# A change to a kernel

A Trainium2 kernel in raw Bass. Each change is traced through the code before it is run; then its result is given, and at the end why.

## The inputs

From the reference program:

~~~python
kernel_name = 'mk_gnn_resnorm_d2_gnn_r16_66db2a'
~~~

The reference program's inputs, by name, type and shape:

~~~text
x: float32 [3125, 256]
src: int32 [100000]
dst: int32 [100000]
edge_type_4: int32 [100000]
L0_gnn_W: float32 [256, 256]
L1_gnn_weights: float32 [4, 4, 256, 256]
L1_gnn_roots: float32 [4, 256, 256]
L1_gnn_biases: float32 [4, 256]
L1_gnn_ln_gamma: float32 [4, 256]
L1_gnn_ln_beta: float32 [4, 256]
~~~

## The kernel

This version passes the check below. Parts that the changes do not touch are left out, as marked.

~~~python
import concourse.bass as bass
from concourse import mybir
from contextlib import ExitStack
# ... lines 4 to 9 stand in the diff
    N, D = x.shape
    E = src.shape[0]
    L, R = weights.shape[0], weights.shape[1]
    P = 128
    NW = -(-N // P)
    TAIL = N - (NW - 1) * P
    NPAD = NW * P
    KT = D // P
    EP = 125
    EC = E // EP
    assert EP * EC == E
    KH, H = 2, 4
    K = 7
    assert KH * (H - 1) < K <= KH * H
    NDE = E * K // NW
    NT = (E - NDE + NW * (P - 1)) // P
    NT += NT % 2
    DT = (NDE + NW * H * (P - 1)) // P
    DT += (NT + DT) % 2
    NTA = NT + DT
    NB = NW * (1 + H)
# ... lines 31 to 41 stand in the diff
    FEW = 4
    DA = 5
    NOWHERE = 2 * AW
    assert NOWHERE + AW <= 6 * 512
    done_at = [(j + 1) * NT // NW for j in range(NW)]
    NPS = 4
# ... lines 48 to 55 left out
    CW = 5
# ... lines 57 to 63 left out
    count_dram = nc.dram_tensor("count_blocks", (ND, P, AW), f32, kind="Internal").ap()
    ctx = ExitStack()
    with ctx:
        def sb(name, shape, dt=f32):
            return ctx.enter_context(nc.sbuf_tensor(name, shape, dt))
        def sem(name):
            return ctx.enter_context(nc.semaphore(name))
        ident = sb("ident", [P, P])
        ones = sb("ones", [P, P])
# ... lines 73 to 79 stand in the diff
        weight = sb("weight", [P, NT])
        win_i = sb("win_i", [1, NT], i32)
# ... lines 82 to 108 stand in the diff
        gamma_sb = sb("gamma_sb", [P, D])
        beta_sb = sb("beta_sb", [P, D])
        xt = sb("xt", [P, 3, D])
        hout = sb("hout", [P, CW, R * D])
        eps_col = sb("eps_col", [P, 1])
        wstats = sb("wstats", [P, 6])
        wmv = sb("wmv", [P, 2])
# ... lines 116 to 130 stand in the diff
        slots = [msg[:, k, :] for k in range(MSGS)] + [hout[:, CW - 1, k * D:(k + 1) * D]
                                                       for k in range(RING - MSGS)]
        y_win, e_win, x_win = (hout[:, 3, k * D:(k + 1) * D] for k in range(3))
        at = [0]
        def tmp(cols, dt=f32):
# ... lines 136 to 140 left out
        hits = (src_i.bitcast(f16)[:, 0:EC], src_i.bitcast(f16)[:, EC:2 * EC],
# ... lines 142 to 153 left out
        val_a, val_b = record[:, :, 0], record[:, :, 1]
        row = pos.bitcast(i32)
        d_lo, rel_win, pos_hi, pos_lo = tmp(EX), tmp(EX), tmp(EC), tmp(EX)
        rw_flat = tmp(SU * R * NW // 2, f16)
        s_hi, d_place = rw_flat[:, 0:EC], rw_flat[:, EC:2 * EC]
        rw_hot = rw_flat.rearrange("p (b s n) -> p b s n", b=2, s=SB)
        assert at[0] <= 12800
# ... lines 161 to 174 stand in the diff
        begun_ge = flat[0:ND, 2 * NTA + NT:2 * NTA + NT + DT]
        a_i, b_i, c_i, e_i = (msg[:, 4 * k:4 * k + 4, :].rearrange("p a b -> p (a b)")[:, 0:NTA]
                              .bitcast(i32) for k in range(4))
        pairs = [flat[:, k * (P * R + P * KH) // 2:(k + 1) * (P * R + P * KH) // 2].bitcast(f16)
# ... lines 179 to 183 left out
        def small(p, cols, dt=f32, slot=0):
# ... lines 185 to 194 left out
        ident16 = small(NB, NB // 2 + 1, f16)[:, 0:NB]
        ident512 = small(NB, NB // 2 + 1, f16)[:, 0:NB]
        one_col = small(EP, NB, f16)[:, 0:2 * NB - 1]
        tot_col = small(NB, 1)
# ... lines 199 to 204 stand in the diff
        n_tiles = small(P, NB, slot=2)
        d_size = small(P, ND, slot=2)
# ... lines 207 to 210 left out
        size_key = sb("size_key", [P, NW])
        place = sb("place", [P, NW])
        order = sb("order", [P, NW])
# ... lines 214 to 220 left out
        pair_a, pair_b = (msg[:, 4 * k:4 * k + 3, :].rearrange("p a b -> p (a b)")[:, 0:NW * NW]
# ... lines 222 to 228 left out
        psum = ctx.enter_context(nc.psum_tensor("psum", [P, 8 * 512], f32))
        banks = [psum[:, i * 512:(i + 1) * 512] for i in range(8)]
        assert 2 * AW <= 6 * 512 and EC // 2 <= 512
# ... lines 232 to 239 stand in the diff
        w0_ps = (banks[2], banks[3], banks[4])
        sa_ps, sb_ps, cnt_ps, misc_ps, inv_ps = banks[0:2], banks[2:4], banks[4], banks[5], banks[6]
# ... lines 242 to 250 left out
        s_tot = sem("s_tot")
        s_base = sem("s_base")
# ... lines 253 to 269 left out
        s_msg = [sem(f"s_msg{k}") for k in range(RING)]
        s_em = sem("s_em")
        s_mm = sem("s_mm")
        s_acc = sem("s_acc")
# ... lines 274 to 278 left out
        s_ab = sem("s_ab")
        s_sq = sem("s_sq")
# ... lines 281 to 287 stand in the diff
        s_xn = sem("s_xn")
        s_xc = sem("s_xc")
# ... lines 290 to 296 left out
        s_fin = sem("s_fin")
# ... lines 298 to 313 left out
        s_free = sem("s_free")
        s_weight = sem("s_weight")
# ... lines 316 to 322 stand in the diff
        s_out = sem("s_out")
        MM0 = BODY
        ACC0 = NPS
        BUF = 2
# ... lines 327 to 332 stand in the diff
        def window_at(eng, j):
            return nc.values_load_multi_w_load_instructions(
                order_i[0:1, bass.ds(j, 1)], engines=[eng], min_val=0, max_val=NW - 1,
                skip_runtime_bounds_check_because="a window's number is below NW")[1][0]
# ... lines 337 to 344 left out
        def apart(eng):
            eng.sem_inc(s_apart, 1)
        @block.sync
        def _(sp):
            for lst, at_ in ((src, src_i), (dst, dst_i), (etype, typ_i)):
                sp.dma_start(at_, lst.rearrange("(p t) -> p t", p=EP)).then_inc(s_edges, 16)
# ... lines 351 to 355 left out
            sp.dma_start(w0_sb[:, :, :], w0.rearrange("(k p) o -> p k o", p=P)).then_inc(s_w0, 16)
# ... lines 357 to 364 left out
            def load_root(l):
# ... lines 366 to 368 left out
                sp.dma_start(bias_sb[:, :], biases[bass.ds(l, 1), :]).then_inc(s_root, 16)
# ... lines 370 to 377 left out
            x1_view = x1_dram.rearrange("(w p) d -> w p d", p=P)
            h_views = [h.rearrange("(r w p) o -> w p r o", r=R, p=P) for h in h_tables]
            for b in range(2):
                sp.wait_ge(s_scat[b], EC // SU * (16 * SS))
            sp.wait_ge(s_sorted, 1)
            sp.dma_start(placed, placed_rows).then_inc(s_back, 16)
            with sp.Fori(0, NC) as c:
                for j in range(CW):
                    sp.wait_ge(s_h0, c * CW + (j + 1))
                    sp.dma_start(h0_view[bass.ds(c * CW + j, 1), :, :]
                                 .rearrange("w p o -> (w p) o"),
                                 hout[:, j, 0:D]).then_inc(s_hw[j], 16)
# ... lines 390 to 394 left out
            def load_cache(q):
                for i in range(K):
                    c = nc.values_load_multi_w_load_instructions(
                        top_i[0:1, i:i + 1], engines=[mybir.EngineType.SP], min_val=0,
                        max_val=NW - 1,
# ... lines 400 to 409 stand in the diff
            for b in range(ND):
# ... lines 411 to 417 stand in the diff
                    load_cache(q)
                    sp.wait_ge(s_hm, q * NW)
                    if q < L:
                        load_weights(q)
# ... lines 422 to 431 stand in the diff
                        sp.wait_ge(s_xn, j + 1)
                        sp.dma_start(x1_view[bass.ds(v, 1), :, :]
                                     .rearrange("w p d -> (w p) d"),
                                     x_win).then_inc(s_x1w, 16)
                    sp.wait_ge(s_half_out, j * 2 + 2 * (q * NW + 1))
                    sp.dma_start(h_views[(q + 1) % 2][bass.ds(v, 1), :, :, :]
                                 .rearrange("w p r o -> (w p) r o"),
                                 hout[:, 0, :].rearrange("p (r o) -> p r o", r=R)
                                 ).then_inc(s_hs, 16)
                def refill(used, j):
# ... lines 442 to 461 stand in the diff
                w0_, w1 = c * CW, min((c + 1) * CW, NW - 1)
# ... lines 463 to 467 left out
        def _(pool):
# ... lines 469 to 476 left out
            pool.memset(before[:, :], 1.0).then_inc(s_pool, 1)
# ... lines 478 to 485 left out
            pool.memset(flat[:, 0:2 * NTA], 0.0).then_inc(s_clear, 1)
# ... lines 487 to 498 left out
            def gather(q, table, rows):
# ... lines 500 to 505 left out
                for t in range(NT):
                    n = q * NT + t
                    if n >= RING:
                        pool.wait_ge(s_mm, MM0 + n + 1 - RING)
# ... lines 510 to 512 left out
                    ).then_inc(s_msg[n % RING], 16)
            pool.wait_ge(s_h0, NW)
            pool.memset(acc, 0.0).then_inc(s_acc, ACC0)
# ... lines 516 to 519 left out
        def _(pe):
            pe.wait_ge(s_const, 1)
            pe.sem_inc(s_hmm, BUF)
# ... lines 523 to 529 left out
            def multiply_window(w):
# ... lines 531 to 533 left out
                for k in range(KT):
                    mm = pe.matmul(w0_ps[s][:, 0:D], xt[:, s, k * P:(k + 1) * P],
                                   w0_sb[:, k, :], start=(k == 0), stop=(k == KT - 1))
                mm.then_inc(s_hmm, 1)
            def column_counts(w, n, first):
                k = first + w
                pe.wait_ge(s_hit, k + 1)
                for h in range(2):
                    mm = pe.matmul(col_ps[0:n, h, :], one_col[:, NB - 1 - w:NB - 1 - w + n],
                                   in_halves(hits[k % HITS])[:, h, :],
                                   start=(w == 0), stop=(w == n - 1))
                mm.then_inc(s_counted, 1)
# ... lines 546 to 554 stand in the diff
                    transpose_window(w + 1)
                multiply_window(w)
            def count_edges():
                for w in range(NW):
                    column_counts(w, NW, 0)
                pe.wait_ge(s_tot, 1)
                to_all_rows(NW, 256)
                pe.wait_ge(s_x, 32)
# ... lines 563 to 568 stand in the diff
                    column_counts(w, NB, NW)
                    if w % 10 == 9:
# ... lines 571 to 577 stand in the diff
                to = rank_ps[w % 2]
# ... lines 579 to 581 left out
                for h in range(2):
# ... lines 583 to 586 left out
                    mm = pe.matmul(to[0:EP, h, :], ident16[:, w:w + 1].to_broadcast([NB, EP]),
                                   in_halves(first_lo)[:, h, :], start=False, stop=True)
                mm.then_inc(s_counted, 1)
# ... lines 590 to 596 left out
            def window_product(q, n, h, k):
                if h == 0 and k == 0:
                    pe.wait_ge(s_xe, n + (ONE0 + 1))
                    pe.wait_ge(s_w, (q + 1) * (16 * KT))
                mm = pe.matmul(win_ps[h][:, :], xt[:, 0, k * P:(k + 1) * P],
                               w_sb[:, k, 2 * h:2 * h + 2, :].rearrange("p r o -> p (r o)"),
                               start=(k == 0), stop=(k == KT - 1))
                if k == KT - 1:
                    mm.then_inc(s_half, 1)
# ... lines 606 to 614 left out
            def window_work(q, work):
                first = 15 if q else 11
                for j in range(NW):
# ... lines 618 to 623 left out
                    for k in range(KT):
                        put(work, NT if j == NW - 2 else at0 + 7 + 2 * KT + k,
                            lambda n=n, k=k: window_root(q, n, k))
# ... lines 627 to 646 stand in the diff
                if q > 0:
                    pe.wait_ge(s_ev, q * NW + ONE0)
                work = {}
                if q < L:
# ... lines 651 to 654 left out
                for t in range(NT):
                    n = q * NT + t
                    run(work, t)
# ... lines 658 to 664 stand in the diff
                        run(work, late)
            pe.sem_inc(s_mm, MM0)
# ... lines 667 to 679 left out
            for ps, n in sums:
                mm = pe.matmul(ps[:, 0:n], zeros16[0:EP, 0:P], zeros16[0:EP, 0:n],
                               start=True, stop=False)
            mm.then_inc(s_sort_mm, SORT0)
# ... lines 684 to 697 left out
            for ps, n in sums:
                mm = pe.matmul(ps[:, 0:n], zeros16[0:EP, 0:P], zeros16[0:EP, 0:n],
                               start=False, stop=True)
            mm.then_inc(s_sorted, 1)
# ... lines 702 to 710 left out
            def build_counts():
# ... lines 712 to 714 left out
                for t in range(DT):
# ... lines 716 to 726 left out
                    if t:
                        pe.wait_ge(s_free, after & 127)
                        for c in range(KH):
                            mm = end_set(shut + c * R * P if c else shut)
# ... lines 731 to 741 left out
                for c in range(KH):
                    mm = end_set((ND - 1) % 2 * AW + c * R * P)
# ... lines 744 to 749 left out
        def _(act):
# ... lines 751 to 754 left out
            act.sem_inc(s_hs, 16)
            act.sem_inc(s_x1w, 16)
            act.sem_inc(s_hev, BUF)
            act.sem_inc(s_free, 2)
            def copy_transpose(c, j):
                act.wait_ge(s_tp, c * CW + (j + 1))
                act.wait_ge(s_hmm, c * CW + (BUF + j - 1))
                act.copy(xt[:, SLOT[j % CW], :], xt_ps[j % CW % 2][:, 0:D]).then_inc(s_xt, 1)
# ... lines 763 to 778 left out
            def window_exp(m):
                act.wait_ge(s_min, m + 1)
                act.activation(e_win, e_win, ACT.Exp).then_inc(s_exp, 1)
            def window_features(n, v):
                act.wait_ge(s_xn, n + 1)
                act.copy(cols(X, v * D, D), x_win).then_inc(s_xc, 1)
            def window_transposed(n):
                act.wait_ge(s_tw, n + 1)
                act.copy(xt[:, 0, :], win_t_ps[:, 0:D]).then_inc(s_xe, 1)
# ... lines 788 to 793 left out
            def window_root_out(n, v):
                act.wait_ge(s_hm, n + 1)
                act.copy(cols(acc, v * D, D), root_ps[:, 0:D]).then_inc(s_ev, 1)
            def final_sd(j):
                act.wait_ge(s_fin, j * NFIN + 4)
                act.activation(wsd[:, :], wmv[:, 1:2], ACT.Sqrt, bias=eps_col[:, :]
                               ).then_inc(s_fsd, 1)
            def flush_counts():
                for b in range(ND):
# ... lines 803 to 808 left out
                    else:
                        act.wait_ge(s_built, DT)
                    if b >= 2:
                        act.wait_ge(s_stored[b % 2], b // 2 * (16 * KH))
                    for k in range(KH):
                        bank = banks[b % 2 * KH + k]
                        c = act.copy(blocks[b % 2 * KH + k], bank)
                    c.then_inc(s_free, 1)
                for h in range(2):
# ... lines 818 to 831 stand in the diff
                    window_sd(n)
                    if j == NW - 1 and not last:
# ... lines 834 to 843 left out
            def serve_first():
# ... lines 845 to 860 left out
                for t0 in range(0, NT, HALF):
# ... lines 862 to 869 left out
                    for i, t in enumerate(tiles):
                        run(work, t)
                        if t >= BODY:
                            act.wait_ge(s_mm, MM0 + t + 1 - BODY)
# ... lines 874 to 924 left out
        def _(dve):
            steps = [0]
            def done(ins, more=0):
                steps[0] += 1
                ins.then_inc(s_dve, 1)
                dve.wait_ge(s_dve, more + steps[0])
# ... lines 931 to 952 left out
            by_window = (lambda a: a.rearrange("p (w v) -> p w v", v=1)
                         .to_broadcast([P, NW, NW]))
            over_windows = (lambda a: a.rearrange("p (w v) -> p w v", w=1)
# ... lines 956 to 959 left out
            def counted_columns(of, n, first):
# ... lines 961 to 965 left out
                dve.wait_ge(s_counted, first + n)
# ... lines 967 to 973 left out
            done(dve.tensor_scalar(ident512, ident16, float(LOW), None, ALU.mult))
            done(dve.memset(one_col, 0.0))
            done(dve.memset(one_col[:, NB - 1:NB], 1.0))
            counted_columns(s_hi, NW, 0)
# ... lines 978 to 996 stand in the diff
                                   accum_out=tot_d[0:EP, :]))
            dve.sem_inc(s_tot, 1)
            done(dve.tensor_scalar(hits[0], d_place, float(KH), 1.0, ALU.is_gt, ALU.add))
# ... lines 1000 to 1016 stand in the diff
                                   ALU.arith_shift_right))
# ... lines 1018 to 1125 left out
            def lane_part(b, t):
                dve.tensor_tensor(lane_hot[:, b, 0:SM, :], lanes(P, SM),
                                  spread(pos_lo, t, P, SM), ALU.is_equal).then_inc(s_lane, 1)
# ... lines 1129 to 1137 left out
            with dve.Fori(0, EC // SU) as i:
                for b in range(2):
                    t = i * SU + b * SB
                    for m in range(SM):
                        k, n = b * SB + m, b * SM + m
                        dve.wait_ge(s_sort_mm, i * SU + (SORT0 + k + 1 - SU))
                        dve.tensor_scalar(tile_hot[:, n, :], iota16[0:EP, :],
                                          pos_hi[:, bass.ds(t + m, 1)], None,
                                          ALU.is_equal).then_inc(s_hot, 1)
# ... lines 1147 to 1160 left out
            dve.scalar_tensor_tensor(dis[:, :], deg[:, :], 0.0, deg_s[:, :],
                                     ALU.is_gt, ALU.mult).then_inc(s_dis, 1)
# ... lines 1163 to 1170 left out
            def split_values(a, b, c, e):
                done(dve.tensor_scalar(c, b, 0, None, ALU.max))
                done(dve.tensor_scalar(c, c, 7, LOWBITS, ALU.bitwise_and,
                                       ALU.logical_shift_left))
                done(dve.tensor_scalar(e, a, 2, None, ALU.arith_shift_right))
                done(dve.tensor_tensor(c, e, c, ALU.bitwise_or))
# ... lines 1177 to 1194 stand in the diff
                a_s, b_s, c_s, e_s = (v[:, 0:NT] for v in (a_i, b_i, c_i, e_i))
                split_values(a_s, b_s, c_s, e_s)
# ... lines 1197 to 1203 left out
                dve.sem_inc(s_sparse, 1)
# ... lines 1205 to 1214 left out
            for t in range(DT):
# ... lines 1216 to 1219 left out
                dve.tensor_scalar(key_hot[t % OH], iota16[:, 0:R * P], d_key[:, t:t + 1], None,
                                  ALU.is_equal).then_inc(s_oh, 1)
# ... lines 1222 to 1234 left out
            def edge_matrix(q, t):
                n = q * NT + t
                dve.tensor_scalar(emat[:, n % BODY, :], iota[:, 0:P], node[:, t:t + 1],
                                  weight[:, t:t + 1], ALU.is_equal, ALU.mult).then_inc(s_em, 1)
            def add_tiles(q, work):
                for t in range(NT):
# ... lines 1241 to 1247 left out
                    dve.wait_ge(s_acc, ACC0 + n)
                    if q == 0:
                        if t not in early:
                            edge_weights(t, w)
                    elif t + HALF < NT:
# ... lines 1253 to 1259 stand in the diff
                    if at > NT:
                        work[at]()
            def first_work(n, v):
                def after(i):
                    dve.wait_ge(s_first, n * NFIRST + i)
                def scaled():
                    dve.wait_ge(s_acc, ACC0 + done_at[n])
# ... lines 1267 to 1285 left out
            def window_work(q, j, v):
# ... lines 1287 to 1294 left out
                def partial():
                    dve.wait_ge(s_acc, ACC0 + q * NT + done_at[j])
# ... lines 1297 to 1313 left out
                def negative():
                    after(4)
                    dve.tensor_scalar(e_win, y_win, 0.0, None, ALU.min).then_inc(s_min, 1)
# ... lines 1317 to 1329 left out
                def own(i):
                    dve.wait_ge(s_fin, j * NFIN + i)
                def sum_of_layers():
                    after(5)
# ... lines 1334 to 1341 stand in the diff
                    dve.bn_stats(var_in, x_win).then_inc(s_fin, 1)
                    own(3)
                    apart(dve)
                    dve.bn_aggr(wmv[:, :], var_in).then_inc(s_fin, 1)
                def final_inverse():
                    dve.wait_ge(s_fsd, j + 1)
                    dve.reciprocal(wrstd[:, :], wsd[:, :]).then_inc(s_fin, 1)
# ... lines 1349 to 1355 left out
            def dense_added(q, j):
                n, v = q * NW + j, window_at(mybir.EngineType.DVE, j)
                a = cols(acc, v * D, D)
                dve.wait_ge(s_used, (n + 1) * K)
                dve.wait_ge(s_acc, ACC0 + q * NT + done_at[j] - DA)
# ... lines 1361 to 1374 stand in the diff
                    v = window_at(mybir.EngineType.DVE, j)
# ... lines 1376 to 1381 stand in the diff
                    for i in after:
                        steps[done_at[j] + i] = ((lambda j=j: begun(j)) if i == 0 else
# ... lines 1384 to 1395 left out
def kernel(**inputs):
# ... lines 1397 to 1409 left out
    rows = -(-n // 128) * 128
    out = nc.dram_tensor("out_0_dram", (n, d), f32, kind="ExternalOutput").ap()
    h0_table = nc.dram_tensor("h0_table", (rows, d), f32, kind="Internal").ap()
    h_tables = [nc.dram_tensor(f"h_table{i}", (r * rows, d), f32, kind="Internal").ap()
                for i in range(2)]
    inv_dram = nc.dram_tensor("inv_dram", (r * rows // 128, 128), f32, kind="Internal").ap()
    x1_dram = nc.dram_tensor("x1_dram", (rows, d), f32, kind="Internal").ap()
# ... lines 1417 to 1421 left out
~~~

## The check

Each version is built for the chip and then run in the instruction-level simulator with its race detector on. The run must end, and the outputs must be finite and agree with the reference within bounds. A version can fail by a data race, a semaphore race, a deadlock, NaN or inf, wrong values, a read of memory that it has not written, or a refusal by the build. The simulator fills memory that was never written with NaN and refuses most reads of bytes that still belong to an earlier tile. The race detector takes semaphore waits and drains, with what follows from them, as order. Queue order serves between TensorE's matmuls and transposes, except in the row-tile case below; on another engine it does not order a compute instruction's write after an earlier compute instruction's read, whatever the distance. It also counts as data races, when nothing orders them, two engines on one PSUM bank and 32-partition quadrant, reads included; two matmuls from different row tiles of one tiling mode into one bank and quadrant; and two Pool instructions in which different Q7 cores both read or both write the same 16 partitions, the cores being counted from each operand's start partition. A wait on an engine's compute instruction covers its earlier compute instructions. Most reads of SBUF or PSUM bytes last written under another tensor's name are refused, padding included.

## Change 1, to the kernel above

~~~diff
--- before.py
+++ after.py
@@ -4,6 +4,7 @@
 def build_program(nc, x, src, dst, etype, w0, weights, roots, biases, gammas, betas, out,
                   h0_table, h_tables, inv_dram, x1_dram, placed_dram):
     f32, f16, i32 = mybir.dt.float32, mybir.dt.float16, mybir.dt.int32
+    f32r = mybir.dt.float32r
     ALU = mybir.AluOpType
     ACT = mybir.ActivationFunctionType
     AXX = mybir.AxisListType.X
@@ -31,11 +32,13 @@
     ND = NW * H
     HALF = 8
     BODY = 2 * HALF
+    MOST = 1 << 14
+    CAP = MOST - EC
+    HI_MASK = -(1 << 11)
     MSGS = 16
     RING = MSGS + 4
     WINS = 8
     AW = KH * R * P
-    AF = 4
     OH = 4
     HITS = 4
     FB = 22
@@ -73,7 +76,6 @@
         before = sb("before", [EP, EP])
         iota = sb("iota", [P, R * P])
         iota16 = sb("iota16", [P, NTA], f16)
-        g_src = sb("g_src", [P, NT], i32)
         g_rel = sb("g_rel", [P, NT], i32)
         node = sb("node", [P, NT])
         key = sb("key", [P, NT])
@@ -82,27 +84,36 @@
         order_i = sb("order_i", [1, NW], i32)
         dis = sb("dis", [P, NW])
         X = sb("X", [P, NW * D])
-        arena = sb("arena", [P, 12800 + 6400])
-        X1 = arena[:, NW * D:2 * NW * D]
-        KA = NW * D // (R * D)
-        hcache = arena[:, 0:KA * R * D].rearrange("p (c r d) -> p c r d", c=KA, r=R)
-        acc = arena[:, 12800:12800 + NW * D]
+        acc = sb("acc", [P, NW * D])[:, :]
+        early_only = ExitStack()
+        def first(name, shape, dt=f32):
+            return early_only.enter_context(nc.sbuf_tensor(name, shape, dt))
+        arena = first("arena", [P, 12800])
         inv_b = arena[:, 0:R * NPAD]
+        w0_sb = first("w0_sb", [P, KT, D])
+        d_key = first("d_key", [P, DT])
+        d_slot = first("d_slot", [P, DT])
+        neg_node = first("neg_node", [P, NT])
+        g_src = first("g_src", [P, NT], i32)
+        early_only.close()
+        cache = sb("cache", [P, K, R, 2, D], f32r)
+        assert K * R * 2 * D <= 12800 + KT * D + 2 * DT + 2 * NT
+        rest = 12800 + KT * D + 2 * DT + 2 * NT - K * R * 2 * D
+        sb("rest", [P, rest])
         msg = sb("msg", [P, MSGS, D])
         idx = sb("idx", [P, 2 * SS], i32)
         EM = 32
-        emat = sb("emat", [P, EM, P])
-        more_blocks = sb("more_blocks", [P, K - AF, R * P])
-        blocks = ([emat[:, BODY + k * R:BODY + (k + 1) * R, :].rearrange("p r d -> p (r d)")
-                   for k in range(AF)] + [more_blocks[:, k, :] for k in range(K - AF)])
-        assert BODY + AF * R <= EM
+        build = first("build", [P, EM, P])
+        early_only.close()
+        emat = sb("emat", [P, BODY, P])
+        counts = sb("counts", [P, K, R * P], f32r)
+        assert BODY * P + K * R * P >= EM * P
+        blocks = [counts[:, k, :] for k in range(K)]
+        raw_blocks = [b.bitcast(f32) for b in blocks]
         found = sb("found", [P, R, P], f16)
         zeros16 = sb("zeros16", [P, R * P], f16)
-        d_key = sb("d_key", [P, DT])
-        d_slot = sb("d_slot", [P, DT])
         end_i = sb("end_i", [1, ND], i32)
         top_i = sb("top_i", [1, K], i32)
-        w0_sb = sb("w0_sb", [P, KT, D])
         w_sb = sb("w_sb", [P, KT, R, D])
         root_sb = sb("root_sb", [P, KT, D])
         bias_sb = sb("bias_sb", [1, D])
@@ -116,15 +127,14 @@
         wsd = sb("wsd", [P, 1])
         wrstd = sb("wrstd", [P, 1])
         wnmr = sb("wnmr", [P, 1])
-        neg_node = sb("neg_node", [P, NT])
         square = hout[:, 1, :]
         assert HALF * P == R * D
         hcache0 = ([hout[:, 2, k * D:(k + 1) * D] for k in range(R)] +
                    [w0_sb[:, k, :] for k in range(KT)])
         hcache0 = hcache0 + [hout[:, 3, 3 * D:4 * D]]
-        h_late = hout[:, 1, :].rearrange("p (r d) -> p r d", r=R)
-        hcaches = [hcache[:, c, :, :] for c in range(KA)] + [h_late]
-        assert K <= len(hcache0) and K <= len(hcaches)
+        masked = hout[:, 1, :].rearrange("p (r d) -> p r d", r=R)
+        x1_slots = [hout[:, 2, k * D:(k + 1) * D] for k in range(2)]
+        assert K <= len(hcache0)
         turns = (hout[0:1, 1, D:R * D].bitcast(i32), hout[0:1, 3, D:R * D].bitcast(i32))
         TURNS = (R - 1) * D // 4
         assert DT <= 2 * TURNS and TURNS % FEW == 0
@@ -161,14 +171,14 @@
         tile_hot = (arena[0:EP, 0:SR * NTA // 2].bitcast(f16)
                     .rearrange("p (s n) -> p s n", s=SR))
         assert SR * NTA // 2 <= 5 * EC + EC // 2 + EC
-        cells = emat[0:EP, :, :].rearrange("p a b -> p (a b)").bitcast(f16)
+        cells = build[0:EP, :, :].rearrange("p a b -> p (a b)").bitcast(f16)
         batch = SB * P
         lane_hot, node_hot = (cells[:, k * 2 * batch:(k + 1) * 2 * batch]
                               .rearrange("p (b s n) -> p b s n", b=2, s=SB) for k in range(2))
         slot_a, slot_b = (cells[:, 4 * batch + k * SR * P:4 * batch + (k + 1) * SR * P]
                           .rearrange("p (s n) -> p s n", s=SR) for k in range(2))
         assert 4 * batch + 2 * SR * P <= 2 * EM * P
-        flat = emat[:, :, :].rearrange("p a b -> p (a b)")
+        flat = build[:, :, :].rearrange("p a b -> p (a b)")
         placed = flat[:, 0:2 * NTA].rearrange("p (t v) -> p t v", v=2)
         assert 2 * NTA + NT + DT <= EM * P
         win_ge = flat[0:NW, 2 * NTA:2 * NTA + NT]
@@ -199,6 +209,13 @@
         start_col = small(NB, 1)
         tot_pick = small(NB, NB)
         tot_d = sb("tot_d", [P, 1])
+        row_n = sb("row_n", [P, K])
+        row_first = sb("row_first", [P, K])
+        row_ok = sb("row_ok", [P, K])
+        part_of = sb("part_of", [P, K])
+        taken = sb("taken", [P, NW])
+        best = sb("best", [P, 1])
+        chosen = sb("chosen", [P, NW])
         d_first = sb("d_first", [P, 1])
         top = sb("top", [P, NW])
         n_tiles_i = small(P, NB, i32, slot=2)
@@ -232,8 +249,8 @@
         col_ps = psum[:, 6 * 512:8 * 512].rearrange("p (h c) -> p h c", h=2)[:, :, 0:EC // 2]
         rank_ps = [psum[:, s * 1024:(s + 1) * 1024].rearrange("p (h c) -> p h c", h=2)
                    [:, :, 0:EC // 2] for s in range(2)]
-        dense_ps = banks[4:6]
-        agg_ps = banks[0:NPS]
+        dense_ps = banks[2:6]
+        agg_ps = [banks[k // 2][:, k % 2 * D:(k % 2 + 1) * D] for k in range(NPS)]
         xt_ps = banks[0:2]
         even_ps, odd_ps = banks[6], banks[7]
         win_t_ps, root_ps, win_ps = even_ps, odd_ps, (odd_ps, even_ps)
@@ -281,7 +298,7 @@
         s_first = sem("s_first")
         s_nmr = sem("s_nmr")
         s_x1w = sem("s_x1w")
-        s_x1 = sem("s_x1")
+        s_x1 = [sem(f"s_x1_{k}") for k in range(2)]
         s_step = sem("s_step")
         s_var = sem("s_var")
         s_wsd = sem("s_wsd")
@@ -316,7 +333,11 @@
         s_stored = [sem(f"s_stored{h}") for h in range(2)]
         s_counts = [sem(f"s_counts{c}") for c in range(K)]
         s_used = sem("s_used")
-        s_hc = sem("s_hc")
+        s_first_cache = sem("s_first_cache")
+        s_hc = [sem(f"s_hc{c}") for c in range(K)]
+        s_masked = sem("s_masked")
+        s_high = sem("s_high")
+        s_split = sem("s_split")
         s_dstep = sem("s_dstep")
         s_dense = sem("s_dense")
         s_outn = sem("s_outn")
@@ -327,6 +348,7 @@
         SORT0 = SU
         ONE0 = 1
         NFIRST, NSTEP, NFIN = 3, 5, 5
+        SPLIT0, SPLITS = 3, 2
         block = ctx.enter_context(nc.Block())
         def cols(tensor, start, n):
             return tensor[:, bass.ds(start, n)]
@@ -400,10 +422,11 @@
                         skip_runtime_bounds_check_because="a chunk's number is below NW")[1][0]
                     if q == 0:
                         sp.dma_start(hcache0[i], h0_view[bass.ds(c, 1), :, :]
-                                     .rearrange("w p o -> (w p) o")).then_inc(s_hc, 16)
+                                     .rearrange("w p o -> (w p) o")).then_inc(s_first_cache, 16)
                     else:
-                        sp.dma_start(hcaches[i], h_views[q % 2][bass.ds(c, 1), :, :, :]
-                                     .rearrange("w p r o -> (w p) r o")).then_inc(s_hc, 16)
+                        sp.dma_start(cache[:, i, :, 1, :].bitcast(f32),
+                                     h_views[q % 2][bass.ds(c, 1), :, :, :]
+                                     .rearrange("w p r o -> (w p) r o")).then_inc(s_hc[i], 16)
             for j in range(CW):
                 sp.wait_ge(s_hw[j], 16 * NC)
             load_cache(0)
@@ -411,7 +434,7 @@
                 sp.wait_ge(s_free, b + 3)
                 for k in range(KH):
                     sp.dma_start(count_dram[b, :, k * R * P:(k + 1) * R * P],
-                                 blocks[b % 2 * KH + k]).then_inc(s_stored[b % 2], 16)
+                                 raw_blocks[b % 2 * KH + k]).then_inc(s_stored[b % 2], 16)
             for q in range(L + 1):
                 if q > 0:
                     sp.wait_ge(s_hs, (q * NW + ONE0) * 16)
@@ -422,10 +445,8 @@
                         load_root(q)
                     if q > 1:
                         load_affine(q - 1)
-                if q == 1:
+                if q == L:
                     sp.wait_ge(s_x1w, (NW + ONE0) * 16)
-                    sp.dma_start(X1.rearrange("p (w d) -> p w d", w=NW),
-                                 x1_dram.rearrange("(w p) d -> p w d", p=P)).then_inc(s_x1, 16)
                 def store(j):
                     v = window_at(mybir.EngineType.SP, j)
                     if q == 0:
@@ -442,20 +463,31 @@
                     for c in range(K):
                         h, k = divmod(c, KH)
                         sp.wait_ge(s_used, used * K + (q * NW * K + c + 1))
-                        sp.dma_start(blocks[c].rearrange("p (o k) -> p o k", o=1),
+                        sp.dma_start(raw_blocks[c].rearrange("p (o k) -> p o k", o=1),
                                      count_dram[bass.ds(j * H + h, 1), :,
                                                 k * R * P:(k + 1) * R * P]
                                      .rearrange("o p k -> p o k")
                                      ).then_inc(s_counts[c], 16)
+                def fetch_x1(j):
+                    v = window_at(mybir.EngineType.SP, j)
+                    if j >= 2:
+                        sp.wait_ge(s_fin, (j - 2) * NFIN + 2)
+                    sp.dma_start(x1_slots[j % 2], x1_view[bass.ds(v, 1), :, :]
+                                 .rearrange("w p d -> (w p) d")).then_inc(s_x1[j % 2], 16)
                 refill(0, 1)
-                with sp.Fori(1, NW - 1) as j:
-                    refill(j, j + 1)
-                    if q < L:
+                if q < L:
+                    with sp.Fori(1, NW - 1) as j:
+                        refill(j, j + 1)
                         store(j - 1)
-                if q < L:
                     refill(NW - 1, 0)
                     store(NW - 2)
                     store(NW - 1)
+                else:
+                    fetch_x1(0)
+                    for j in range(1, NW - 1):
+                        refill(j, j + 1)
+                        fetch_x1(j)
+                    fetch_x1(NW - 1)
             ov = acc.rearrange("p (w d) -> p w d", w=NW)
             sp.wait_ge(s_outn, NW)
             for c in range(NC):
@@ -546,9 +578,13 @@
             def to_all_rows(n, at):
                 pe.matmul(misc_ps[:, at:at + n], ones[0:n, :], tot_pick[0:n, 0:n],
                           start=True, stop=True).then_inc(s_base, 1)
+            def row_sums():
+                pe.wait_ge(s_tot, 2)
+                pe.matmul(misc_ps[0:EP, 0:K], before[:, :], row_n[0:EP, :],
+                          start=True, stop=True).then_inc(s_base, 1)
             def dense_sums():
-                pe.wait_ge(s_tot, 2)
-                pe.matmul(misc_ps[0:EP, 0:1], before[:, :], tot_d[0:EP, :],
+                pe.wait_ge(s_tot, 3)
+                pe.matmul(misc_ps[0:EP, K:K + 1], before[:, :], tot_d[0:EP, :],
                           start=True, stop=True).then_inc(s_base, 1)
             def first_product(w):
                 if w + 1 < NW:
@@ -563,6 +599,8 @@
                 pe.wait_ge(s_w0, 16)
                 transpose_window(0)
                 for w in range(NW // 2):
+                    if w == NW // 4:
+                        row_sums()
                     first_product(w)
                 dense_sums()
                 for w in range(NB):
@@ -571,7 +609,7 @@
                         first_product(NW // 2 + w // 10)
                 for w in range(NW // 2 + NB // 10, NW):
                     first_product(w)
-                pe.wait_ge(s_tot, 3)
+                pe.wait_ge(s_tot, 4)
                 to_all_rows(NB, 128)
             def rank(w):
                 k = NW + NB + w
@@ -627,20 +665,22 @@
             def dense_product(q, j, i):
                 n, (c, r) = q * NW + j, divmod(i, R)
                 if i == 0:
-                    pe.wait_ge(s_hc, (q + 1) * (16 * K))
+                    if q == 0:
+                        pe.wait_ge(s_first_cache, 16 * K)
                     if n:
                         pe.wait_ge(s_dense, n)
                 if r == 0:
                     pe.wait_ge(s_counts[c], (n + 1) * 16)
+                    if q and j == 0:
+                        pe.wait_ge(s_split, (q - 1) * K + c + 1)
                 if q:
-                    to, first = dense_ps[r // 2][:, r % 2 * D:(r % 2 + 1) * D], r % 2 == 0
-                    last = r % 2 == 1
-                    rows = hcaches[c][:, r, :]
+                    mm = pe.matmul(dense_ps[r], blocks[c][:, r * P:(r + 1) * P],
+                                   cache[:, c, r, :, :].rearrange("p s d -> p (s d)"),
+                                   start=(c == 0), stop=(c == K - 1))
                 else:
-                    to, first, rows = dense_ps[0][:, 0:D], r == 0, hcache0[c]
-                    last = r == R - 1
-                mm = pe.matmul(to, blocks[c][:, r * P:(r + 1) * P], rows,
-                               start=(c == 0 and first), stop=(c == K - 1 and last))
+                    mm = pe.matmul(dense_ps[0][:, 0:D], raw_blocks[c][:, r * P:(r + 1) * P],
+                                   hcache0[c], start=(c == 0 and r == 0),
+                                   stop=(c == K - 1 and r == R - 1))
                 if r == R - 1:
                     mm.then_inc(s_used, 1)
             def aggregate(q):
@@ -658,7 +698,7 @@
                     pe.wait_ge(s_em, n + 1)
                     pe.wait_ge(s_msg[n % RING], (n // RING + 1) * 16)
                     pe.wait_ge(s_acc, ACC0 + n + 1 - NPS)
-                    pe.matmul(agg_ps[n % NPS][:, 0:D], emat[:, n % BODY, :], slots[n % RING],
+                    pe.matmul(agg_ps[n % NPS], emat[:, n % BODY, :], slots[n % RING],
                               start=True, stop=True).then_inc(s_mm, 1)
                 for late in sorted(work):
                     if late >= NT:
@@ -818,14 +858,19 @@
                     act.wait_ge(s_stored[h], (ND + 1 - h) // 2 * (16 * KH))
                 for c in range(K):
                     h, k = divmod(c, KH)
-                    act.dma_start(blocks[c], count_dram[h, :, k * R * P:(k + 1) * R * P]
+                    act.dma_start(raw_blocks[c], count_dram[h, :, k * R * P:(k + 1) * R * P]
                                   ).then_inc(s_counts[c], 16)
             def window_out(n, v):
                 for h in range(2):
                     window_half_out(n, h)
                 window_root_out(n, v)
+            def high_parts(q):
+                for c in range(K):
+                    act.wait_ge(s_masked, (q - 1) * K + c + 1)
+                    act.copy(cache[:, c, :, 0, :], masked).then_inc(s_high, 1)
             def serve_messages(q, last=False):
                 u = None
+                high_parts(q)
                 for j in range(NW):
                     n = q * NW + j
                     v = window_at(mybir.EngineType.Activation, j)
@@ -978,19 +1023,38 @@
             dve.sem_inc(s_tot, 1)
             done(dve.memset(pos, 0.0))
             done(dve.memset(d_place, 0.0))
+            done(dve.memset(taken[:, :], 0.0))
             dve.wait_ge(s_base, 1)
-            done(dve.scalar_tensor_tensor(size_key[:, :], misc_ps[:, 256:256 + NW], 32.0,
-                                          iota[:, 0:NW], ALU.mult, ALU.add))
-            done(dve.tensor_tensor(pair_a, over_windows(size_key[:, :]),
-                                   by_window(size_key[:, :]), ALU.is_gt))
-            done(dve.tensor_reduce(place[:, :], pair_a, AXX, ALU.add))
-            done(dve.tensor_tensor(pair_a, over_windows(place[:, :]), by_window(iota[:, 0:NW]),
-                                   ALU.is_equal))
-            done(dve.tensor_tensor(pair_b, pair_a, over_windows(iota[:, 0:NW]), ALU.mult))
-            done(dve.tensor_reduce(top[:, :], pair_b, AXX, ALU.add))
+            for i in range(K):
+                done(dve.scalar_tensor_tensor(place[:, :], taken[:, :], float(-CAP),
+                                              misc_ps[:, 256:256 + NW], ALU.mult, ALU.add))
+                done(dve.tensor_scalar(place[:, :], place[:, :], 0.0, float(CAP),
+                                       ALU.max, ALU.min))
+                done(dve.scalar_tensor_tensor(size_key[:, :], place[:, :], 32.0, iota[:, 0:NW],
+                                              ALU.mult, ALU.add))
+                done(dve.tensor_reduce(best[:, :], size_key[:, :], AXX, ALU.max))
+                dve.scalar_tensor_tensor(chosen[:, :], size_key[:, :], best[:, :], iota[:, 0:NW],
+                                         ALU.is_equal, ALU.mult, accum_out=top[:, i:i + 1])
+                done(dve.scalar_tensor_tensor(order[:, :], size_key[:, :], best[:, :],
+                                              taken[:, :], ALU.is_equal, ALU.mult,
+                                              accum_out=part_of[:, i:i + 1]))
+                done(dve.scalar_tensor_tensor(taken[:, :], size_key[:, :], best[:, :],
+                                              taken[:, :], ALU.is_equal, ALU.add))
             done(dve.tensor_copy(top_i[:, :], top[0:1, 0:K]))
             for i in range(K):
-                done(dve.tensor_scalar(hits[2], s_hi, top[0:EP, i:i + 1], float(i + 1),
+                done(dve.tensor_scalar(hits[2], s_hi, top[0:EP, i:i + 1], 0.0,
+                                       ALU.is_equal, ALU.add, accum_out=row_n[0:EP, i:i + 1]))
+            dve.sem_inc(s_tot, 1)
+            dve.wait_ge(s_base, 2)
+            done(dve.scalar_tensor_tensor(row_first[0:EP, :], part_of[0:EP, :], float(-CAP),
+                                          misc_ps[0:EP, 0:K], ALU.mult, ALU.add))
+            done(dve.tensor_scalar(row_ok[0:EP, :], row_first[0:EP, :], 0.0, None, ALU.is_ge))
+            done(dve.scalar_tensor_tensor(row_ok[0:EP, :], row_first[0:EP, :], float(CAP),
+                                          row_ok[0:EP, :], ALU.is_lt, ALU.mult))
+            done(dve.tensor_tensor(row_ok[0:EP, :], row_ok[0:EP, :], iota[0:EP, 1:K + 1],
+                                   ALU.mult))
+            for i in range(K):
+                done(dve.tensor_scalar(hits[2], s_hi, top[0:EP, i:i + 1], row_ok[0:EP, i:i + 1],
                                        ALU.is_equal, ALU.mult))
                 done(dve.tensor_tensor(d_place, d_place, hits[2], ALU.add))
             done(dve.tensor_scalar(hits[2], d_place, 0.0, None, ALU.is_gt, ALU.add,
@@ -1000,17 +1064,22 @@
             for h in range(2, H):
                 done(dve.tensor_scalar(hits[1], d_place, float(h * KH), None, ALU.is_gt))
                 done(dve.tensor_tensor(hits[0], hits[0], hits[1], ALU.add))
-            dve.wait_ge(s_base, 2)
-            done(dve.tensor_copy(d_first[0:EP, :], misc_ps[0:EP, 0:1]))
+            dve.wait_ge(s_base, 3)
+            done(dve.tensor_copy(d_first[0:EP, :], misc_ps[0:EP, K:K + 1]))
             done(dve.tensor_tensor_scan(runs[2], one_row, hits[2], d_first[0:EP, :],
                                         ALU.mult, ALU.add))
             done(dve.scalar_tensor_tensor(hits[2], runs[2], float(NDE), hits[2],
                                           ALU.is_le, ALU.mult))
+            done(dve.scalar_tensor_tensor(hits[1], hits[0], float(-KH), d_place,
+                                          ALU.mult, ALU.add))
+            done(dve.scalar_tensor_tensor(hits[1], hits[1], float(KH - 1), hits[2],
+                                          ALU.add, ALU.mult))
+            dve.scalar_tensor_tensor(val_b, hits[1], float(P * 8), val_b, ALU.mult, ALU.add)
             done(dve.tensor_tensor(hits[0], hits[0], hits[2], ALU.mult))
             done(dve.scalar_tensor_tensor(d_hi, hits[0], float(NW), d_hi, ALU.mult, ALU.add))
             counted_columns(d_hi, NB, NW)
             dve.sem_inc(s_tot, 1)
-            dve.wait_ge(s_base, 3)
+            dve.wait_ge(s_base, 4)
             done(dve.tensor_scalar(n_tiles_i[:, :], misc_ps[:, 128:128 + NB], float(P - 1), None,
                                    ALU.add))
             done(dve.tensor_scalar(n_tiles_i[:, :], n_tiles_i[:, :], 7, None,
@@ -1177,18 +1246,12 @@
                 done(dve.tensor_scalar(b, b, 3, None, ALU.arith_shift_right))
                 done(dve.tensor_scalar(a, a, 3, None, ALU.bitwise_and))
             a_d, b_d, c_d, e_d = (v[:, NT:NTA] for v in (a_i, b_i, c_i, e_i))
-            split_values(a_d, b_d, c_d, e_d)
+            done(dve.tensor_scalar(c_d, a_d, 2, P - 1, ALU.arith_shift_right, ALU.bitwise_and))
+            done(dve.tensor_scalar(e_d, b_d, 10, None, ALU.arith_shift_right))
+            dve.scalar_tensor_tensor(d_slot[:, :], e_d, float(P), c_d, ALU.mult, ALU.add)
+            done(dve.tensor_scalar(b_d, b_d, 3, P - 1, ALU.arith_shift_right, ALU.bitwise_and))
+            done(dve.tensor_scalar(a_d, a_d, R - 1, None, ALU.bitwise_and))
             done(dve.scalar_tensor_tensor(d_key[:, :], a_d, float(P), b_d, ALU.mult, ALU.add))
-            done(dve.tensor_scalar(e_d, c_d, P - 1, None, ALU.bitwise_and))
-            done(dve.tensor_copy(d_slot[:, :], e_d))
-            done(dve.tensor_scalar(c_d, c_d, 7, None, ALU.arith_shift_right))
-            chunk, part = e_d.bitcast(f32), a_d.bitcast(f32)
-            done(dve.tensor_copy(chunk, c_d))
-            for i in range(K):
-                if i % KH:
-                    done(dve.tensor_scalar(part, chunk, top[:, i:i + 1], float(i % KH * P),
-                                           ALU.is_equal, ALU.mult))
-                    done(dve.tensor_tensor(d_slot[:, :], d_slot[:, :], part, ALU.add))
             dve.sem_inc(s_decoded, 1)
             dve.wait_ge(s_decoded, 1)
             def sparse_edges():
@@ -1253,7 +1316,7 @@
                         edge_matrix(q, t + HALF)
                     dve.wait_ge(s_mm, MM0 + n + 1)
                     a = cols(acc, w * D, D)
-                    dve.tensor_tensor(a, a, agg_ps[n % NPS][:, 0:D], ALU.add).then_inc(s_acc, 1)
+                    dve.tensor_tensor(a, a, agg_ps[n % NPS], ALU.add).then_inc(s_acc, 1)
                     if t + 1 in work:
                         work[t + 1]()
                 for at in sorted(work):
@@ -1334,8 +1397,8 @@
                     dve.scalar_tensor_tensor(e_win, y_win, -1.0, x_old, ALU.add, ALU.add
                                              ).then_inc(s_fin, 1)
                     own(1)
-                    dve.wait_ge(s_x1, 16)
-                    dve.tensor_tensor(x_win, e_win, cols(X1, v * D, D), ALU.add
+                    dve.wait_ge(s_x1[j % 2], (j // 2 + 1) * 16)
+                    dve.tensor_tensor(x_win, e_win, x1_slots[j % 2], ALU.add
                                       ).then_inc(s_fin, 1)
                 def final_variance():
                     own(2)
@@ -1361,14 +1424,25 @@
                 if q == 0:
                     dve.tensor_tensor(a, a, dense_ps[0][:, 0:D], ALU.add).then_inc(s_dense, 1)
                 else:
-                    for r in range(R):
-                        if r:
-                            dve.wait_ge(s_dstep, (n - NW) * (R - 1) + r)
+                    for i in range(2 * R):
+                        r, part = divmod(i, 2)
+                        if i:
+                            dve.wait_ge(s_dstep, (n - NW) * (2 * R - 1) + i)
                         s = dve.scalar_tensor_tensor(
-                            a, dense_ps[r // 2][:, r % 2 * D:(r % 2 + 1) * D],
+                            a, dense_ps[r][:, part * D:(part + 1) * D],
                             cols(inv, v + r * NW, 1), a, ALU.mult, ALU.add)
-                        s.then_inc(s_dstep if r < R - 1 else s_dense, 1)
+                        s.then_inc(s_dstep if i < 2 * R - 1 else s_dense, 1)
                 dve.wait_ge(s_dense, n + 1)
+            def cache_mask(q, c):
+                dve.wait_ge(s_hc[c], q * 16)
+                dve.wait_ge(s_high, (q - 1) * K + c)
+                dve.tensor_scalar(masked.bitcast(i32), cache[:, c, :, 1, :].bitcast(i32),
+                                  HI_MASK, None, ALU.bitwise_and).then_inc(s_masked, 1)
+            def cache_rest(q, c):
+                dve.wait_ge(s_high, (q - 1) * K + c + 1)
+                dve.tensor_tensor(cache[:, c, :, 1, :], cache[:, c, :, 1, :].bitcast(f32),
+                                  cache[:, c, :, 0, :].bitcast(f32), ALU.subtract
+                                  ).then_inc(s_split, 1)
             def window_steps(q):
                 parts = {}
                 def begun(j):
@@ -1376,6 +1450,11 @@
                     parts[j] = window_work(q, j, v) if q else first_work(j, v)
                     parts[j][0]()
                 steps = {}
+                if q:
+                    for c in range(K):
+                        steps[SPLIT0 + c * SPLITS] = lambda c=c: cache_mask(q, c)
+                        steps[SPLIT0 + 1 + c * SPLITS] = lambda c=c: cache_rest(q, c)
+                assert SPLIT0 + K * SPLITS <= done_at[0] - DA
                 after = sorted(window_work(q, 0, 0) if q else first_work(0, 0))
                 for j in range(NW):
                     steps[done_at[j] - DA] = lambda j=j: dense_added(q, j)
~~~

### Trace

1. Hunks in order.
- `f32r`, `CAP`, `HI_MASK` are added and `AF` goes.
- `g_src`, `arena`, `w0_sb`, `d_key`, `d_slot` and `neg_node` move into the released scope `early_only`. `cache` and `rest` take their bytes, and `acc` becomes its own tensor.
- `build` is released. `emat` (BODY) and `counts` (f32r) take its bytes, and `blocks`/`raw_blocks` live in `counts`.
- `masked` is `hout[:,1]`, `x1_slots` are in `hout[:,2]`, and `cells`/`flat` move to `build`.
- Seven small tensors are added.
- PSUM: `dense_ps = banks[2:6]`, and `agg_ps` becomes four half-banks in banks 0 and 1.
- Semaphores: `s_x1[2]`, `s_first_cache`, `s_hc[K]`, `s_masked`, `s_high`, `s_split`.
- SP: cache loads, raw block DMAs, `fetch_x1`.
- PE: `row_sums`, renumbered `s_tot`, f32r `dense_product`, the aggregation target.
- ACT: `high_parts`.
- DVE: greedy top-K selection, slot decode, the `agg_ps` add, the `x1_slots` read, an 8-step `dense_added`, `cache_mask` and `cache_rest`.

2. Shapes. `psum` banks hold 512 fp32 columns. `HALF * P == R * D` gives R·D = 1024. `dense_ps[r]` over four banks with 2·D columns each gives R = 4, D = 256. With NPS = 4, `agg_ps[0]` is bank 0 columns 0-255, `[1]` is bank 0 columns 256-511, `[2]` is bank 1 low, and `[3]` is bank 1 high. In the passing version each slot had its own bank (`banks[0:NPS]`).

3. Setup semaphores. DVE now increments `s_tot` four times: after the window counts, after `row_n`, after `tot_d`, and after the second `counted_columns`. PE waits for 1, 2 (`row_sums`), 3 (`dense_sums`) and 4. PE increments `s_base` in the order `to_all_rows`, `row_sums`, `dense_sums`, `to_all_rows`, and DVE waits for 1, 2, 3 and 4. The chain alternates: tot1→base1→tot2→base2→tot3→base3→tot4→base4, with no cycle. Does PE write `misc_ps` (bank 5) while DVE still reads it? The loop reads of `misc_ps[:, 256:256 + NW]` are in `done`, before `sem_inc(s_tot, 1)` number 2, so `row_sums` follows them. The `row_first` read is in `done` before increment 3. Both are ordered.

4. DVE instructions added outside `done`.
- `chosen` with `accum_out=top[:, i]` has no wait of its own. It reads `size_key` and `best`, both finished in `done`. The next instruction is in `done`, and a wait covers earlier instructions, so `size_key` is not rewritten before the read.
- The `val_b` update reads `hits[1]` (done). The next instruction writes `hits[0]`, which it does not touch, and is in `done`.
- The `d_slot` instruction reads `e_d` and `c_d`. The next one writes `b_d`, a different slice of `msg`, and is in `done`.
These three close on the following `done`.

5. Released names. `counts` and `emat` overlay `build`: 16·128 + 7·512 = 5632 words ≥ 4096. `counts` is written under its own name by `act.copy(blocks[...])` before SP reads `raw_blocks`, behind `s_free`. In `cache`, half 1 is written by the DMA (`s_hc[i]`) and half 0 by `high_parts`, before the matmul's `s_split` wait. `hcache0` still uses `w0_sb` at q = 0 under that name, and the cache DMA for q = 1 comes after `s_hs` ≥ (NW + ONE0)·16. The last readers of `inv_b`, `g_src`, `neg_node` and of `flat` in the sparse pass are in left-out lines, so their order against the overlay writes cannot be shown.

6. f32r operands. The DMAs use `.bitcast(f32)` on both f32r tensors, so they are not casting DMAs on HWDGE. The Trainium skill, DMA: Bandwidth & Descriptors, says a float32r destination always casts, and the bitcast removes that. The matmul output is 512 fp32 columns, one bank. Whether DMA-written bytes may feed an f32r matmul, the Trainium skill does not say.

7. Aggregation loop, PE side, with ACC0 = 4 and NPS = 4. Matmul n waits `s_em` ≥ n+1, `s_msg`, and `s_acc` ≥ `ACC0 + n + 1 - NPS` = n+1. Pool's memset sets `s_acc` to 4, and each DVE add raises it by 1. So matmul n needs only adds 0..n−4 complete.
- n = 0: bank 0 low, needs 1, met by the memset.
- n = 1: bank 0 high, needs 2, met by the memset.
- n = 2 and 3: bank 1, need 3 and 4, met.
- n = 5: bank 0 high, needs 6, that is adds 0 and 1.

8. DVE side. Add n waits `s_acc` ≥ ACC0 + n and `s_mm` ≥ MM0 + n + 1, then reads `agg_ps[n % NPS]` on all 128 partitions. Add 0 reads bank 0 low once matmul 0 is complete. Is matmul 1, which writes bank 0 high on all quadrants, ordered against add 0? Add 0 does not wait for matmul 1, because its wait value is MM0 + 1. Matmul 1's `s_acc` wait of 2 is met without add 0.

9. Could `s_em` or `s_msg` supply the order? For q > 0, `edge_matrix(q, t + HALF)` is issued 8 tiles ahead, so `s_em` ≥ n+1 comes from a DVE instruction issued at step t−8, before add n−8. It says nothing about add n−1. The gather for slot n waits on `s_mm` ≥ MM0 + n + 1 − RING, 20 tiles back. At q = 0 the `emat` producer waits `s_mm` ≥ MM0 + t + 1 − BODY, 16 tiles back, and its remaining lines are left out. The middle trip is the same: matmul n = 4m+1 needs adds up to 4m−3 only, while add 4m reads the other half of bank 0. The same holds for n = 4m+3 against add 4m+2 in bank 1. The waits were sized for four separate banks and were not changed by the diff.

10. The Trainium skill, PSUM — Partial Sum Buffer, states that two engines on one bank and quadrant collide even at disjoint columns, and the check counts such a pair as a data race. `start=True` on matmul 4m+1 clears only bits, so values alone would survive. The unordered PE write and DVE read of one bank remain.

11. Remaining places.
- Mask chain at q = 1: mask 0 needs `s_high` ≥ 0, ACT copy 0 follows `s_masked` 1, rest 0 needs `s_high` 1, and mask 1 needs `s_high` 1, so `masked` is rewritten only after it is copied.
- `s_dstep` counts 7 per window, matching `(n - NW) * 7 + i`.
- `dense_ps` reuse waits on `s_dense` ≥ n.
- `fetch_x1(j)` waits `s_fin` ≥ (j−2)·5 + 2, the increment of the add that read that slot. Each slot has its own semaphore.
- `masked` shares `hout[:,1]` with `square`, whose users are left out.

12. Weighing. The build risks are the f32r handling and the overlay sizes, and no printed line shows a refusal. A stale-name read in the `build`/`emat`/`counts` overlay would come earlier, but it depends on unseen lines. The bank sharing of `agg_ps` is visible in the printed waits, and it is unordered from the first tiles of q = 0 and for q > 0. The forecast is a PSUM bank conflict between the aggregation matmul n+1 and DVE add n in banks 0 and 1, reported as a data race.

Verdict before the run: it fails with a data race (chance of passing: 6 in 100).

### Result

The version read memory that it had not written, or went out of bounds.

~~~text
RuntimeError: Attempt to read data for sbuf tensor msg (id: 28) accessed memory that's potentially conflicting with
  - g_src (line 90, 
~~~

## Trying a fix

The cut message says that a read of `msg` touches bytes last written as `g_src`; id 28 belongs to `msg`, line 90 to `g_src`. The change releases six early tensors and sizes `rest` from their bare column counts. SBUF tensors are likely padded to 32 bytes per partition, separately for `d_key`, `d_slot`, `neg_node` and `g_src`. `cache` and `rest` are rounded fewer times, so `msg` starts inside `g_src`. Up to 7 words may be lost four times, 28 in all; `rest` must supply them. The `build` overlay has whole rows and needs nothing. Steps 7 to 10 also hold: `agg_ps` halves share banks unordered. Four whole banks cure that, so the two f32r parts accumulate into `dense_ps` in banks 4 and 5, keeping the waits' depth.

~~~diff
--- before.py
+++ after.py
@@ -100,5 +100,5 @@
         assert K * R * 2 * D <= 12800 + KT * D + 2 * DT + 2 * NT
         rest = 12800 + KT * D + 2 * DT + 2 * NT - K * R * 2 * D
-        sb("rest", [P, rest])
+        sb("rest", [P, rest + 32])
         msg = sb("msg", [P, MSGS, D])
         idx = sb("idx", [P, 2 * SS], i32)
@@ -250,6 +250,6 @@
         rank_ps = [psum[:, s * 1024:(s + 1) * 1024].rearrange("p (h c) -> p h c", h=2)
                    [:, :, 0:EC // 2] for s in range(2)]
-        dense_ps = banks[2:6]
-        agg_ps = [banks[k // 2][:, k % 2 * D:(k % 2 + 1) * D] for k in range(NPS)]
+        dense_ps = banks[4:6]
+        agg_ps = [banks[k][:, 0:D] for k in range(NPS)]
         xt_ps = banks[0:2]
         even_ps, odd_ps = banks[6], banks[7]
@@ -675,7 +675,10 @@
                         pe.wait_ge(s_split, (q - 1) * K + c + 1)
                 if q:
-                    mm = pe.matmul(dense_ps[r], blocks[c][:, r * P:(r + 1) * P],
-                                   cache[:, c, r, :, :].rearrange("p s d -> p (s d)"),
-                                   start=(c == 0), stop=(c == K - 1))
+                    to = dense_ps[r // 2][:, r % 2 * D:(r % 2 + 1) * D]
+                    for part in range(2):
+                        mm = pe.matmul(to, blocks[c][:, r * P:(r + 1) * P],
+                                       cache[:, c, r, part, :],
+                                       start=(c == 0 and r % 2 == 0 and part == 0),
+                                       stop=(c == K - 1 and r % 2 == 1 and part == 1))
                 else:
                     mm = pe.matmul(dense_ps[0][:, 0:D], raw_blocks[c][:, r * P:(r + 1) * P],
@@ -1425,12 +1428,11 @@
                     dve.tensor_tensor(a, a, dense_ps[0][:, 0:D], ALU.add).then_inc(s_dense, 1)
                 else:
-                    for i in range(2 * R):
-                        r, part = divmod(i, 2)
-                        if i:
-                            dve.wait_ge(s_dstep, (n - NW) * (2 * R - 1) + i)
+                    for r in range(R):
+                        if r:
+                            dve.wait_ge(s_dstep, (n - NW) * (R - 1) + r)
                         s = dve.scalar_tensor_tensor(
-                            a, dense_ps[r][:, part * D:(part + 1) * D],
+                            a, dense_ps[r // 2][:, r % 2 * D:(r % 2 + 1) * D],
                             cols(inv, v + r * NW, 1), a, ALU.mult, ALU.add)
-                        s.then_inc(s_dstep if i < 2 * R - 1 else s_dense, 1)
+                        s.then_inc(s_dstep if r < R - 1 else s_dense, 1)
                 dve.wait_ge(s_dense, n + 1)
             def cache_mask(q, c):
~~~

The 32 extra words exceed the 28 that four roundings can lose, so `msg` starts past `g_src`. Each aggregation slot again has its own bank, and `s_dstep` counts three per window. One `start` per dense bank clears its bits before both column ranges are filled. The new risks are 128 more bytes per partition, f32r operands accumulating over two parts, and unseen last readers of `square`, `arena` or `build` that the first fault hid. Chance of passing: 57 in 100.

The patched version passed the check.

The run confirms that the patched version passes, though it was not run on a chip, and that the overlap is cured. The 32-byte padding was a guess. "Up to 7 words" is too high: `NT` and `DT` are even, so each tensor loses at most 6, 24 in all. The bank hunks, which no run tested alone, give up one double-width matmul per `r` and the half-bank slots.

## Why change 1 failed

The check's rule decides: most reads of bytes last written under another tensor's name are refused, padding included, and this one was. A filler for a released scope whose tensors are still live must therefore reach the end of the last one as it was placed. In the original kernel `g_src` came from `sb` and was never released, so nothing could be placed on it. Harm on a chip follows if index words of `g_src` overlap, not padding alone, and the message names bytes last written as `g_src`.

The trace in hindsight. Step 1 recorded "`cache` and `rest` take their bytes" without checking that they cover them, and step 5 summed only the `build` overlay, correctly. No step asked where `msg` starts. The printed code showed the risk: `rest` has zero margin, DT and NT are made even but otherwise follow from the edge count, `g_src` is last in the scope and `msg` follows `rest`. Step 12 suspected "the `build`/`emat`/`counts` overlay", the wrong one. Its "no printed line shows a refusal" passed over the exact-fit `rest` line, and its verdict, a data race, is not what the run reported.

The unordered bank sharing of steps 7 to 10 follows from the printed waits for q > 0. At q = 0 it also rests on left-out lines: `edge_weights(t, w)` comes after the wait for add n−1, and how matmul n depends on it is not printed, so step 12's "from the first tiles of q = 0" is not shown. No run reported the sharing: the read was refused first, and the patched version, which cures both together, does not have it. Step 10's "values alone would survive" is wrong for the chip: the Trainium skill, PSUM — Partial Sum Buffer, says that colliding readers mostly get wrong data.

To carry over. When a scope of still-live tensors is released and a filler tensor is sized to cover it, compare the filler with the padded sizes and check where the next allocated tensor starts. An exact sum of unpadded lengths leaves no room for per-tensor padding.
